# A change to a kernel

A Trainium2 kernel in raw Bass. Each change is traced through the code before it is run; then its result is given, and at the end why.

## The inputs

The reference program's inputs, by name, type and shape:

~~~text
L0_attn_x: float32 [4, 1024, 128]
L0_attn_log_A_diag: float32 [128, 16]
L0_attn_B_w: float32 [16, 128]
L0_attn_C_w: float32 [128, 16]
L0_attn_D_vec: float32 [128]
L0_ffn_ln1_w: float32 [128]
L0_ffn_ln1_b: float32 [128]
L0_ffn_ln2_w: float32 [128]
L0_ffn_ln2_b: float32 [128]
L0_ffn_conv_w: float32 [128, 1, 3]
L0_ffn_attn_w: float32 [128, 384]
L0_ffn_proj_w: float32 [128, 128]
L0_ffn_router_w: float32 [128, 4]
L0_ffn_expert_wv: float32 [4, 128, 1024]
L0_ffn_expert_proj: float32 [4, 512, 128]
~~~

## The kernel

This version passes the check below. Parts that the changes do not touch are left out, as marked.

~~~python
from contextlib import ExitStack
import numpy as np
import concourse.bass as bass
from concourse import mybir
F32 = mybir.dt.float32
BF16 = mybir.dt.bfloat16
U32 = mybir.dt.uint32
ALU = mybir.AluOpType
ACT = mybir.ActivationFunctionType
AX_X = mybir.AxisListType.X
P = 128
NB = 4
T = 1024
D = 128
S = 16
CH = 8
G = D * S // P
# ... lines 18 to 20 left out
KT = T // P
NE = 4
DFF = 512
FT = DFF // P
EPS = 1e-5
# ... lines 26 to 31 stand in the diff
SCALE = float(1.0 / np.sqrt(np.float32(HD)))
VC = 9
VW = 32
C_IDENT, C_MASKQ, C_MASKK = 0, P, 2 * P
C_COS, C_SIN = 3 * P, 3 * P + T
C_DS = C_SIN + T
C_DD = C_DS + S
C_PU = C_DD + 8
C_PI = C_PU + 1
C_CM = C_PI + CH
C_ONE = C_CM + CH
C_LOW = C_ONE + P
C_K = C_LOW + P
# ... lines 45 to 51 stand in the diff
    c[:, C_IDENT:C_IDENT + P] = np.eye(P)
    c[:, C_MASKQ:C_MASKQ + P] = np.where(n[None, :] > n[:, None], MASKED, 0.0)
    c[:, C_MASKK:C_MASKK + P] = np.where(n[:, None] > n[None, :], MASKED, 0.0)
    inv = (1.0 / 10000.0 ** (np.arange(0, HD, 2, dtype=np.float32) / HD)).astype(np.float32)
    freq = np.arange(T, dtype=np.float32)[None, :] * inv[:, None]
    d = n % HD
    c[:, C_COS:C_COS + T] = np.cos(freq)[d % (HD // 2)]
    c[:, C_SIN:C_SIN + T] = np.sin(freq)[d % (HD // 2)] * np.where(d < HD // 2, -1, 1)[:, None]
    c[:, C_DS:C_DS + S] = (n % S)[:, None] == np.arange(S)[None, :]
    c[:, C_DD:C_DD + 8] = (n // S)[:, None] == np.arange(8)[None, :]
    j = n // S
    r = np.arange(CH)
    c[:, C_PU] = -(CH - 1 - j)
    c[:, C_PI:C_PI + CH] = -np.maximum(r[None, :] - j[:, None], 0)
    c[:, C_CM:C_CM + CH] = r[None, :] >= j[:, None]
    c[:, C_ONE:C_ONE + P] = 1.0
    c[:, C_LOW:C_LOW + P] = n[:, None] < n[None, :]
    c[:, C_K:C_K + NB * KT] = P * np.arange(NB * KT)
# ... lines 70 to 75 stand in the diff
        self.eng, self.sem, self.base, self.n = eng, sem, 0, 0
    def done(self, ins):
        ins.then_inc(self.sem, 1)
        self.n += 1
    def sync(self):
        self.eng.wait_ge(self.sem, self.base + self.n)
    def link(self, ins):
        self.done(ins)
        self.sync()
# ... lines 85 to 103 left out
def place(n, heads, i):
    at = heads.index(i)
    per = 4 if n == 128 else 2 if n == 256 else 1
    return at // per, (at % per) * n
def layer_kernel(nc, const, x, log_a, b_w, c_w, d_vec, ln1_w, ln1_b, ln2_w, ln2_b, conv_w,
                 attn_w, proj_w, router_w, expert_wv, expert_proj, out):
    ctx = ExitStack()
    with ctx:
        def sb(name, shape, dt=F32):
            return ctx.enter_context(nc.sbuf_tensor(name, shape, dt))
        def sem(name):
            return ctx.enter_context(nc.semaphore(name))
        cst = sb("cst", [P, C_COS])
        small = sb("small", [P, C_ALL - C_DS])
        def con(at, n):
            return small[:, at - C_DS:at - C_DS + n]
        ident = cst[:, C_IDENT:C_IDENT + P]
        ident_b = sb("ident_b", [P, P], BF16)
        mask_q = sb("mask_q", [P, P], BF16)
        mask_k = sb("mask_k", [P, P], BF16)
        w_qkv = sb("w_qkv", [P, 3 * D])
        w_rot = sb("w_rot", [P, 2 * D])
        w_proj = sb("w_proj", [P, D])
        w_router = sb("w_router", [P, NE])
        vecs = sb("vecs", [P, 8])
        x1 = sb("x1", [P, NB, CH, D])
        v_all = sb("v_all", [P, NB, KT, NH, VC])
        o_all = sb("o_all", [P, NB, KT, D])
# ... lines 132 to 138 stand in the diff
                self.at = region
            def __call__(self, name, shape, dt=F32):
                size = int(np.prod(shape[1:])) * (2 if dt == BF16 else 4)
                t = nc.alloc_sbuf_tensor_at(name, shape, dt, offset=self.at)
                self.at += -(-size // 64) * 64
                assert self.at <= nc.sbuf_usable_end, (name, self.at)
                return t
        ra = Region()
        cos = ra("cos", [P, T])
        sin = ra("sin", [P, T])
# ... lines 149 to 188 left out
        pT = [rb(f"pT{n}", [P, T]) for n in range(4)]
# ... lines 190 to 194 left out
        m_part = [rb(f"m_part{j}", [32, P], BF16) for j in range(3)]
        rden = [rb(f"rden{n}", [P, 4, 4]) for n in range(2)]
        w_exp = rb("w_exp", [P, NE, WE])
        rc = Region()
# ... lines 199 to 205 stand in the diff
        hvc = [rc(f"hvc{u}", [P, 4, CH]) for u in range(2)]
        scc = [rc(f"scc{u}", [P, 4, CH]) for u in range(2)]
        lmax = [rc(f"lmax{u}", [P, CH]) for u in range(2)]
        pick = [rc(f"pick{u}", [P, CH, NE]) for u in range(2)]
        left = [rc(f"left{u}", [P, CH]) for u in range(2)]
        rowc = [rc(f"rowc{u}", [P, NE]) for u in range(2)]
        incl = [rc(f"incl{u}", [P, CH, NE]) for u in range(2)]
        offs = [rc(f"offs{u}", [P, NE]) for u in range(2)]
        rank = [rc(f"rank{u}", [P, CH]) for u in range(2)]
        count = rc("count", [P, NE])
        zero8 = rc("zero8", [P, CH])
# ... lines 217 to 222 stand in the diff
        jump_e = rc("jump_e", [P, NE])
        past = rc("past", [P, TILES, NE])
        past_j = rc("past_j", [P, TILES, NE])
# ... lines 226 to 245 stand in the diff
        s_weights = sem("weights_loaded")
        s_experts = sem("experts_loaded")
        s_set_act = sem("setup_act")
        s_set_dve = sem("setup_dve")
# ... lines 250 to 301 left out
        s_acc = [sem(f"acc_started{u}") for u in range(2)]
        s_varc = [sem(f"variance2_ready{u}") for u in range(2)]
        s_sdc = [sem(f"deviation2_ready{u}") for u in range(2)]
        s_zz = [sem(f"zz_ready{u}") for u in range(2)]
# ... lines 306 to 310 left out
        s_rp = [sem(f"ranks_ready{u}") for u in range(2)]
        s_dest = [sem(f"rows_chosen{u}") for u in range(2)]
        s_scat = [sem(f"tokens_scattered{u}") for u in range(2)]
        s_zfree = [sem(f"zz_free{u}") for u in range(2)]
# ... lines 315 to 332 stand in the diff
        block = ctx.enter_context(nc.Block())
        VC_CREDIT = ROPE_CREDIT = CAST3_CREDIT = 1
        STORED_CREDIT = 16
        MR_CREDIT, EX_CREDIT, PV_CREDIT, OC_CREDIT, OT_CREDIT = 2, 2, 4, 1, 2
        OTR_CREDIT, OUT_CREDIT, ZFREE_CREDIT, PK_CREDIT = 1, 16, 1, 1
        NMU, NEU = len(MAXU), len(EXPU)
        STAGE = 16 * 13
        MROW = 16 * 3
        HALF0 = sum(1 for e in EXPU if e[0] == 0)
        def tile_turn(k, slot):
            if isinstance(k, int):
                return 16 * (k // 4 + 1)
            return 4 * (k - slot) + 16
        @block.sync
        def _(sp):
            for dst, src in (
                (cst[:, :], const[:, 0:C_COS]), (small[:, :], const[:, C_DS:C_ALL]),
# ... lines 350 to 353 left out
            ):
                sp.dma_start(dst, src).then_inc(s_params, 16)
            for u in range(2):
                sp.dma_start(xt[u][:, :, :], x_v[u]).then_inc(s_x[u], 16)
            for dst, src in (
                (w_qkv[:, :], attn_w), (cos[:, :], const[:, C_COS:C_COS + T]),
                (sin[:, :], const[:, C_SIN:C_SIN + T]),
                (w_proj[:, :], proj_w), (w_router[:, :], router_w),
                (vecs[:, 0:1], ln1_w.rearrange("(d o) -> d o", o=1)),
                (vecs[:, 1:2], ln1_b.rearrange("(d o) -> d o", o=1)),
                (vecs[:, 2:3], ln2_w.rearrange("(d o) -> d o", o=1)),
                (vecs[:, 3:4], ln2_b.rearrange("(d o) -> d o", o=1)),
                (vecs[:, 4:7], conv_w.rearrange("c o k -> c (o k)")),
            ):
                sp.dma_start(dst, src).then_inc(s_weights, 16)
# ... lines 369 to 379 stand in the diff
                        for j, s, credit in ((0, s_cast1, 0), (1, s_cast2, 0), (2, s_cast3, CAST3_CREDIT)):
                            sp.wait_ge(s[k], 2 * i + u + 1 + credit)
                            dst = dram[2 * i + u].rearrange("h j d t -> j h d t")[j]
                            sp.dma_start(dst, part[k][j][:, :]
                                         ).then_inc(s_stored[k], 16)
            for k in range(2):
                sp.wait_ge(s_stored[k], 16 * 3 * NB + STORED_CREDIT)
            sp.wait_ge(s_clear, 2)
            def stage(b, g):
                q_g = q_parts[b].rearrange("h j d t -> (j d) h t")[:, 4 * g:4 * g + 4, :]
                k_g = k_parts[b].rearrange("h j d t -> (j d) h t")[:, 4 * g:4 * g + 4, :]
                for i in range(3):
                    sp.dma_start(qs[g][24 * i:24 * i + 24, :, :], q_g).then_inc(s_stage[g], 16)
                    for j in range(3):
                        at = 24 * i + 8 * j
                        sp.dma_start(ks[g][at:at + 8, :, :], k_g[8 * i:8 * i + 8]).then_inc(s_stage[g], 16)
                sp.dma_start(qs[g][96:99, :, :], zero3[:, :].unsqueeze(1).broadcast_to([3, 4, T])
                             ).then_inc(s_stage[g], 16)
            def max_rows(n, g):
                sp.wait_ge(s_mp, n + 1)
                for j in range(3):
                    sp.dma_start(qs[g][96 + j:97 + j, :, :], m_part[j][:, :]).then_inc(s_mrow, 16)
            for g in range(HG):
                stage(0, g)
                if g == 1:
                    for e in range(NE):
                        sp.dma_start(w_exp[:, e, 0:2 * DFF], expert_wv[e]).then_inc(s_experts, 16)
# ... lines 407 to 409 left out
            for g in range(HG):
                if g >= 1:
                    max_rows(g - 1, g - 1)
                if g >= 2:
                    sp.wait_ge(s_es, NEU * (g - 1))
                    stage(1, g - 2)
            with sp.Fori(1, NB - 1) as b:
                for g in range(HG):
                    max_rows(4 * b + g - 1, (g + 3) % 4)
                    sp.wait_ge(s_es, NEU * (4 * b + g - 1))
                    stage(b + 1 if g >= 2 else b, (g + 2) % 4)
            for g in range(HG):
                n = 4 * (NB - 1) + g
                max_rows(n - 1, (g + 3) % 4)
                if g < 2:
# ... lines 425 to 431 stand in the diff
            sp.wait_ge(s_tail, 16 * NE)
# ... lines 433 to 456 stand in the diff
        def _(pe):
            mm = nc.tensor.matmul
            def tp(out_, in_, k=P):
                return nc.tensor.transpose(out_, in_, ident[0:k, 0:k])
            pe.sem_inc(s_mr, MR_CREDIT)
            pe.sem_inc(s_ex, EX_CREDIT)
            for u in range(2):
                pe.sem_inc(s_vc[u], VC_CREDIT)
                pe.sem_inc(s_rope[u], ROPE_CREDIT)
            pe.sem_inc(s_oc, OC_CREDIT)
            for u in range(2):
                pe.sem_inc(s_rp[u], PK_CREDIT)
            pe.wait_ge(s_params, 16 * 8)
            tp(ps[:, 0, 0:S], bw_s[:, :], S).then_inc(s_set_pe, 1)
# ... lines 471 to 474 left out
            tp(ps[:, 2, G:2 * G], cw_g[:, :], G).then_inc(s_set_pe, 1)
# ... lines 476 to 558 left out
            def exp_unit(n, g, idx):
# ... lines 560 to 565 left out
                for h in heads:
                    bank, col = place(nq, heads, h)
                    first = col == 0
# ... lines 569 to 589 left out
            def turn_max(n, par):
                pe.wait_ge(s_mg, n + 1)
                tp(ps[0:32, MISC, 0:P], mx[par][:, :, :].rearrange("p h t -> p (h t)")).then_inc(s_mt, 1)
# ... lines 593 to 643 left out
            pe.wait_ge(s_on, 2 * 4 * NB - 1)
            turn_out(4 * NB - 1, 1)
            pe.wait_ge(s_on, 2 * 4 * NB)
            pe.wait_ge(s_experts, 16 * 2 * NE)
            with pe.Fori(0, 2) as i:
                for u in range(2):
                    pe.wait_ge(s_oin[u], i + 1)
                    for t in range(KT):
                        last = tp(ps[:, 4 * u + t // 4, (t % 4) * P:(t % 4 + 1) * P], o_in[u][:, t, :])
                    last.then_inc(s_otr[u], 1)
                for u in range(2):
                    pe.wait_ge(s_oca[u], i + 1)
                    for r in range(CH):
                        last = mm(ps[:, 4 * u + 2 + r // 4, (r % 4) * P:(r % 4 + 1) * P],
                                  ocT[u][:, :, r], w_proj[:, :], start=(r % 4 == 0), stop=True,
                                  skip_group_check=True)
                    last.then_inc(s_pj[u], 1)
# ... lines 661 to 667 stand in the diff
                    for r in range(CH):
                        last = mm(ps[:, 4 * u + 2, r * NE:(r + 1) * NE], h2T[u][:, r, :], w_router[:, :],
                                  start=(r == 0), stop=True, skip_group_check=True)
                    last.then_inc(s_lg[u], 1)
                for u in range(2):
                    pe.wait_ge(s_rc[u], i + 1)
                    mm(ps[:, 4 * u + 3, 0:NE], con(C_LOW, P), rowc[u][:, :], start=True, stop=True,
                       skip_group_check=True)
                    mm(ps[:, 4 * u + 3, NE:2 * NE], con(C_ONE, P), rowc[u][:, :], start=False, stop=True,
# ... lines 677 to 719 stand in the diff
        def _(act):
            A = nc.scalar.activation
            for k in range(2):
                act.sem_inc(s_stored[k], STORED_CREDIT)
            act.sem_inc(s_pv, PV_CREDIT)
            act.sem_inc(s_ot, OT_CREDIT)
            act.wait_ge(s_params, 16 * 8)
            A(lg_d[:, :], lg_d[:, :], ACT.Exp)
            A(lg_g[:, :], lg_g[:, :], ACT.Exp).then_inc(s_set_act, 1)
            act.wait_ge(s_set_dve, 2)
            A(pu[:, :], aT[:, :], ACT.Exp, scale=small[:, C_PU - C_DS:C_PU - C_DS + 1])
            for r in range(CH):
                at = C_PI - C_DS + r
# ... lines 733 to 737 left out
            with act.Fori(0, 2) as i:
                for u in range(2):
                    act.wait_ge(s_xtr[u], i + 1)
                    A(xT[u][:, 0:4, :], ps[:, 4 * u, :].rearrange("p (r c) -> p r c", c=P),
                      ACT.Copy).then_inc(s_xTa[u], 1)
                for m in range(2):
                    for u in range(2):
                        act.wait_ge(s_var[u], 2 * i + m + 1)
                        src = mv[u][:, :, 1] if m == 0 else sc[u][:, 3, :]
                        A(sc[u][:, 4 * m, :], src, ACT.Sqrt, bias=eps_t[:, 0:1]).then_inc(s_sd[u], 1)
# ... lines 748 to 755 left out
                for k in range(2):
                    for u in range(2):
# ... lines 758 to 760 left out
                        A(part[k][0][:, :], tq[k][:, :], ACT.Copy).then_inc(s_cast1[k], 1)
                        act.wait_ge(s_rest1[k], m + 1)
                        A(part[k][1][:, :], tr[k][:, :], ACT.Copy).then_inc(s_cast2[k], 1)
# ... lines 764 to 769 left out
            def negate_max(n, first=False):
# ... lines 771 to 773 left out
                A(m_neg[:, :], ps[0:32, 5, 0:P], ACT.Copy, scale=-1.0).then_inc(s_mn, 1)
            def copy_out(n, half):
# ... lines 776 to 778 left out
                A(oT[half][:, :], ps[:, 4, :], ACT.Copy).then_inc(s_oc, 1)
            def exps(n, max_n):
                for k, (half, j, q0, nq, heads) in enumerate(EXPU):
# ... lines 782 to 785 left out
                    if nq == 384:
                        src = ps[:, pair:pair + 2, 0:nq]
                        dst = pT[k % 4][:, 0:w].rearrange("p (h q) -> p h q", h=2)
                    else:
                        src = banks(pair, 2)[:, 0:w]
                        dst = pT[k % 4][:, 0:w]
                    A(dst, src, ACT.Exp, scale=SCALE).then_inc(s_ex, 1)
# ... lines 793 to 805 left out
            with act.Fori(0, 2) as i:
                for u in range(2):
                    act.wait_ge(s_otr[u], i + 1 + OTR_CREDIT)
                    A(ocT[u][:, :, :].rearrange("c p r -> c (p r)"), banks(4 * u, 2), ACT.Copy
                      ).then_inc(s_oca[u], 1)
                for u in range(2):
                    act.wait_ge(s_varc[u], i + 1)
                    A(scc[u][:, 0, :], mvc[u][:, :, 1], ACT.Sqrt, bias=eps_t[:, 0:1]).then_inc(s_sdc[u], 1)
                for u in range(2):
                    act.wait_ge(s_zt[u], i + 1)
                    A(h2T[u][:, :, :].rearrange("c r p -> c (r p)"), banks(4 * u, 2), ACT.Identity,
                      scale=vecs[:, 2:3], bias=vecs[:, 3:4]).then_inc(s_h2[u], 1)
            def turned(k, s2, first=False):
# ... lines 819 to 846 stand in the diff
                    A(scc[u][:, 0, :], mvc[u][:, :, 1], ACT.Sqrt, bias=eps_t[:, 0:1]).then_inc(s_sdc[u], 1)
        @block.vector
        def _(dve):
            V = nc.vector
            chain = Chain(dve, s_dve)
            for k in range(2):
                dve.sem_inc(s_cast3[k], CAST3_CREDIT)
            def merge_halves(to, stats, tmp):
                m0, m1, v0, v1 = (stats[:, :, c] for c in (1, 4, 2, 5))
                V.tensor_tensor(tmp[:, 0, :], m0, m1, ALU.add)
                V.tensor_tensor(tmp[:, 1, :], m0, m1, ALU.subtract)
                chain.link(V.tensor_tensor(tmp[:, 2, :], v0, v1, ALU.add))
                V.tensor_scalar(to[:, :, 0], tmp[:, 0, :], 0.5, None, ALU.mult)
                chain.link(V.scalar_tensor_tensor(out=tmp[:, 3, :], in0=tmp[:, 1, :], scalar=0.25,
                                                  in1=tmp[:, 1, :], op0=ALU.mult, op1=ALU.mult))
                return V.scalar_tensor_tensor(out=to[:, :, 1], in0=tmp[:, 2, :], scalar=1.0 / D,
                                              in1=tmp[:, 3, :], op0=ALU.mult, op1=ALU.add)
            V.memset(eps_t[:, :], EPS)
            V.memset(b_pad[:, :], 0.0)
            for u in range(2):
                V.memset(hT[u][:, 0:2], 0.0)
            V.memset(zero3[:, :], 0.0)
            V.memset(zrow[:, :], 0.0).then_inc(s_zrow, 1)
            dve.wait_ge(s_params, 16 * 8)
            V.tensor_copy(ident_b[:, :], ident)
            V.tensor_copy(mask_q[:, :], cst[:, C_MASKQ:C_MASKQ + P])
            V.tensor_copy(mask_k[:, :], cst[:, C_MASKK:C_MASKK + P])
            V.tensor_scalar(diag_d[:, :], ident, dv[:, 0:1], None, ALU.mult)
            V.tensor_copy(c_rep[:, :, :], cw_d[:, :].unsqueeze(1).broadcast_to([P, CH, S]))
            dve.wait_ge(s_set_act, 1)
            V.tensor_scalar(a_rep[:, :, :], lg_d[:, :].unsqueeze(1).broadcast_to([P, CH, S]),
                            RATE_MAX, None, ALU.min)
            chain.link(V.tensor_scalar(lg_g[:, :], lg_g[:, :], RATE_MAX, None, ALU.min))
            V.tensor_tensor(diag_d[:, :], diag_d[:, :], ident, ALU.add).then_inc(s_set_dve, 1)
# ... lines 881 to 896 left out
            for r in range(CH):
                at = C_CM - C_DS + r
# ... lines 899 to 905 left out
            with dve.Fori(0, 2) as i:
# ... lines 907 to 938 left out
                for u in range(2):
                    dve.wait_ge(s_hT[u], i + 1)
                    for k in range(3):
                        if k == 0:
                            ins = V.tensor_scalar(hc[u][:, :], hT[u][:, 0:T], vecs[:, 4:5], None, ALU.mult)
                        else:
                            ins = V.scalar_tensor_tensor(out=hc[u][:, :], in0=hT[u][:, k:T + k],
# ... lines 946 to 960 left out
            for k in range(2):
                dve.wait_ge(s_stored[k], 16 * 3 * NB + STORED_CREDIT)
# ... lines 963 to 982 left out
            def normalise(n, b, eg, half):
# ... lines 984 to 988 left out
                V.tensor_tensor(dst, o[:, :, :, 0:HD], rden[half][:, :, :].unsqueeze(3).broadcast_to([P, 4, 4, HD]),
                                ALU.mult).then_inc(s_on, 1)
# ... lines 991 to 1010 left out
            with dve.Fori(1, NB) as b:
# ... lines 1012 to 1015 left out
                assert chain.n == B_CHAIN, chain.n
            chain.base, chain.n = base + B_CHAIN * (NB - 1), 0
            step(None, None, 4 * NB - 2, NB - 1, 2, NB - 1)
            step(None, None, 4 * NB - 1, NB - 1, 3, NB - 1)
            normalise(4 * NB - 1, NB - 1, 3, 1)
            def moments(u, src):
                for r in range(CH):
# ... lines 1023 to 1038 stand in the diff
            with dve.Fori(0, 2) as i:
                chain.base, chain.n = base + C_CHAIN * i, 0
                for u in range(2):
                    dve.wait_ge(s_pj[u], i + 1)
                    V.tensor_tensor(x2[u][:, :, :], x1[:, 2 * i + u, :, :],
                                    banks(4 * u + 2, 2).rearrange("p (r d) -> p r d", d=D), ALU.add
                                    ).then_inc(s_x2[u], 1)
                for u in range(2):
# ... lines 1047 to 1053 stand in the diff
                    pk = pick[u]
                    chain.link(V.tensor_reduce(lmax[u][:, :], lg, AX_X, ALU.max))
                    chain.link(V.tensor_tensor(pk[:, :, :], lg, lmax[u][:, :].unsqueeze(2).broadcast_to([P, CH, NE]),
                                               ALU.is_ge))
                    chain.link(V.tensor_scalar(left[u][:, :], pk[:, :, 0], -1.0, 1.0, ALU.mult, ALU.add))
                    for e in range(1, NE):
                        chain.link(V.tensor_tensor(pk[:, :, e], pk[:, :, e], left[u][:, :], ALU.mult))
                        if e < NE - 1:
                            chain.link(V.tensor_tensor(left[u][:, :], left[u][:, :], pk[:, :, e], ALU.subtract))
                    V.tensor_reduce(rowc[u][:, :], pk[:, :, :].rearrange("p r e -> p e r"), AX_X, ALU.add
# ... lines 1064 to 1067 left out
                for u in range(2):
                    dve.wait_ge(s_rp[u], i + 1 + PK_CREDIT)
# ... lines 1070 to 1087 left out
            for e in range(1, NE):
                chain.link(V.tensor_tensor(cum_e[:, e:e + 1], cum_e[:, e:e + 1], cum_e[:, e - 1:e], ALU.add))
            V.tensor_scalar(jump_e[:, :], tiles_e[:, :], -float(P), float(REGION), ALU.mult, ALU.add)
            chain.link(V.tensor_tensor(past[:, :, :], con(C_TI, TILES).unsqueeze(2).broadcast_to([P, TILES, NE]),
                                       cum_e[:, :].unsqueeze(1).broadcast_to([P, TILES, NE]), ALU.is_ge))
            chain.link(V.tensor_tensor(past_j[:, :, :], past[:, :, :],
                                       jump_e[:, :].unsqueeze(1).broadcast_to([P, TILES, NE]), ALU.mult))
            V.tensor_reduce(tile_f[:, 0, :], past[:, :, :], AX_X, ALU.add)
            chain.link(V.tensor_reduce(tile_f[:, 1, :], past_j[:, :, :], AX_X, ALU.add))
# ... lines 1097 to 1125 stand in the diff
            F_CHAIN = 8
            base = chain.base + chain.n
# ... lines 1128 to 1141 stand in the diff
            G_ = nc.gpsimd
            for u in range(2):
                pool.sem_inc(s_otr[u], OTR_CREDIT)
                pool.sem_inc(s_out[u], OUT_CREDIT)
                pool.sem_inc(s_zfree[u], ZFREE_CREDIT)
            G_.memset(ones[:, :], 1.0).then_inc(s_pool, 1)
            G_.memset(v_all[:, :, :, :, :].rearrange("p b t h c -> p (b t h c)"), 1.0).then_inc(s_pool, 1)
            pool.wait_ge(s_weights, 16 * 10)
            for k in range(2):
                w = w_qkv[:, k * D:(k + 1) * D].rearrange("c (h a d) -> c h a d", a=2, d=HD // 2)
                r = w_rot[:, k * D:(k + 1) * D].rearrange("c (h a d) -> c h a d", a=2, d=HD // 2)
                G_.tensor_copy(r[:, :, 0, :], w[:, :, 1, :])
                G_.tensor_copy(r[:, :, 1, :], w[:, :, 0, :])
            pool.wait_ge(s_set_act, 2)
            G_.tensor_copy(decay[:, :, :], ph[:, CH - 1, :].unsqueeze(2).broadcast_to([P, G, P])
                           ).then_inc(s_pool, 1)
            pool.wait_ge(s_pool, 3)
            G_.memset(decay[:, :, 0:1], 0.0).then_inc(s_set_pool, 1)
            with pool.Fori(0, 2) as i:
# ... lines 1161 to 1165 left out
                for k in range(2):
                    for u in range(2):
                        m = 2 * i + u
                        pool.wait_ge(s_rope[u], 2 * i + k + 1 + ROPE_CREDIT)
                        G_.tensor_tensor(tq[k][:, :], tq[k][:, :], tr[k][:, :], ALU.add).then_inc(s_sum[k], 1)
# ... lines 1171 to 1178 left out
            for k in range(2):
                pool.wait_ge(s_stored[k], 16 * 3 * NB + STORED_CREDIT)
# ... lines 1181 to 1185 left out
            G_.memset(vs[1][:, :, :, :].rearrange("p t h c -> p (t h c)"), 0.0).then_inc(s_clear, 1)
# ... lines 1187 to 1191 left out
            def max_parts(n, first=False):
# ... lines 1193 to 1195 left out
                G_.tensor_tensor(m_part[0][:, :], m_neg[:, :], ones[:, :], ALU.mult).then_inc(s_mpc, 1)
                pool.wait_ge(s_mpc, 3 * n + 1)
                G_.tensor_tensor(m_res[:, :], m_neg[:, :], m_part[0][:, :], ALU.subtract).then_inc(s_mpc, 1)
                pool.wait_ge(s_mpc, 3 * n + 2)
                G_.tensor_tensor(m_part[1][:, :], m_res[:, :], ones[:, :], ALU.mult).then_inc(s_mpc, 1)
                pool.wait_ge(s_mpc, 3 * n + 3)
                G_.tensor_tensor(m_part[2][:, :], m_res[:, :], m_part[1][:, :], ALU.subtract).then_inc(s_mp, 1)
# ... lines 1203 to 1215 left out
            with pool.Fori(0, 2) as i:
                for u in range(2):
                    pool.wait_ge(s_otr[u], i + OTR_CREDIT)
                    pool.wait_ge(s_on, 2 * 4 * NB)
                    G_.tensor_copy(o_in[u][:, :, :], o_all[:, 2 * i + u, :, :]).then_inc(s_oin[u], 1)
                for u in range(2):
                    pool.wait_ge(s_x2[u], i + 1)
                    pool.wait_ge(s_on, 2 * 4 * NB)
                    G_.tensor_tensor(x1[:, 2 * i + u, :, :], x1[:, 2 * i + u, :, :], x2[u][:, :, :], ALU.add
                                     ).then_inc(s_acc[u], 1)
                for u in range(2):
                    pool.wait_ge(s_on, 2 * 4 * NB)
                    pool.wait_ge(s_dest[u], i + 1)
                    for r in range(CH):
                        G_.indirect_dma_start(
                            out=h_sorted, out_offset=bass.IndirectOffsetOnAxis(ap=dest_now[u][:, r:r + 1], axis=0),
                            in_=zz[u][:, r, :], in_offset=None).then_inc(s_scat[u], 16)
                for u in range(2):
                    pool.wait_ge(s_scat[u], 16 * CH * (i + 1))
                    pool.sem_inc(s_zfree[u], 1)
# ... lines 1236 to 1265 stand in the diff
_OUTS = [((NB, T, D), "float32")]
def kernel(**inputs):
    import numpy as _np
    import concourse.bacc as _bacc
# ... lines 1270 to 1283 left out
~~~

## The check

Each version is built for the chip and then run in the instruction-level simulator with its race detector on. The run must end, and the outputs must be finite and agree with the reference within bounds. A version can fail by a data race, a semaphore race, a deadlock, NaN or inf, wrong values, a read of memory that it has not written, or a refusal by the build. The simulator fills memory that was never written with NaN and refuses most reads of bytes that still belong to an earlier tile.

## Change 1, to the kernel above

~~~diff
--- before.py
+++ after.py
@@ -26,6 +26,7 @@
 TILES = NB * KT + NE
 REGION = NB * T + P
 ROWS = NE * REGION + NE * P
+DI = D + 1
 WE = 2 * DFF + FT * D
 MASKED = -1e30
 RATE_MAX = 1e4
@@ -45,7 +46,9 @@
 C_TI = C_K + NB * KT
 C_ER = C_TI + TILES
 C_P = C_ER + NE
-C_ALL = C_P + 1
+C_ID = C_P + 1
+C_IDZ = C_ID + NB * CH
+C_ALL = C_IDZ + 2 * NE
 def constants():
     c = np.zeros((P, C_ALL), np.float32)
     n = np.arange(P)
@@ -70,6 +73,9 @@
     c[:, C_TI:C_TI + TILES] = np.arange(TILES)
     c[:, C_ER:C_ER + NE] = REGION * np.arange(NE) - 1
     c[:, C_P] = n
+    c[:, C_ID:C_ID + NB * CH] = (np.arange(NB)[None, :, None] * T + CH * n[:, None, None]
+                                 + np.arange(CH)[None, None, :]).reshape(P, NB * CH)
+    c[:, C_IDZ:C_IDZ + 2 * NE] = NB * T + n[:, None] + P * np.arange(2 * NE)[None, :]
     return c
 class Chain:
     def __init__(self, eng, sem):
@@ -132,7 +138,6 @@
         eps_t = sb("eps_t", [P, 1])
         ones = sb("ones", [32, P])
         zero3 = sb("zero3", [3, T], BF16)
-        zrow = sb("zrow", [P, D])
         region = nc.sbuf_base + 64 - nc.sbuf_base % 64
         class Region:
             def __init__(self):
@@ -199,7 +204,7 @@
         o_in = [rc(f"o_in{u}", [P, KT, D]) for u in range(2)]
         ocT = [rc(f"ocT{u}", [P, P, CH]) for u in range(2)]
         x2 = [rc(f"x2{u}", [P, CH, D]) for u in range(2)]
-        zz = [rc(f"zz{u}", [P, CH, D]) for u in range(2)]
+        zz = [rc(f"zz{u}", [P, CH, DI]) for u in range(2)]
         h2T = [rc(f"h2T{u}", [P, CH, P]) for u in range(2)]
         stc = [rc(f"stc{u}", [P, CH, 6]) for u in range(2)]
         mvc = [rc(f"mvc{u}", [P, CH, 2]) for u in range(2)]
@@ -217,6 +222,7 @@
         dest = rc("dest", [P, NB, CH], U32)
         dest_now = [rc(f"dest_now{u}", [P, CH], U32) for u in range(2)]
         tail = rc("tail", [P, NE], U32)
+        zrow = rc("zrow", [P, 2 * NE, DI])
         above = rc("above", [P, NE, NB * KT])
         tiles_e = rc("tiles_e", [P, NE])
         cum_e = rc("cum_e", [P, NE])
@@ -226,20 +232,22 @@
         tile_f = rc("tile_f", [P, 2, TILES])
         tile_expert = rc("tile_expert", [P, TILES], U32)
         tile_row = rc("tile_row", [P, TILES], U32)
-        h_row = [rc(f"h_row{k}", [P, D]) for k in range(4)]
+        h_row = [rc(f"h_row{k}", [P, DI]) for k in range(4)]
         hT_t = [rc(f"hT_t{k}", [P, P]) for k in range(2)]
-        w_st = [rc(f"w_st{k}", [P, WE]) for k in range(2)]
-        gate = [rc(f"gate{k}", [P, FT, P]) for k in range(2)]
-        act_v = [rc(f"act_v{k}", [P, FT, P]) for k in range(2)]
+        gate = [rc(f"gate{k}", [P, DFF]) for k in range(2)]
+        act_v = [rc(f"act_v{k}", [P, DFF]) for k in range(2)]
+        act_T = [rc(f"act_T{k}", [P, FT, P]) for k in range(2)]
         y_row = [rc(f"y_row{k}", [P, D]) for k in range(4)]
+        y_id = [rc(f"y_id{k}", [P, 1], U32) for k in range(4)]
+        yg = [rc(f"yg{u}", [P, CH, D]) for u in range(2)]
         assert rc.at <= rb.at - 4 * NE * WE
         ps = ctx.enter_context(nc.psum_tensor("ps", [P, 8, 512], F32))
         def banks(a, n):
             return ps[:, a:a + n, :].rearrange("p a c -> p (a c)")
         q_parts = nc.dram_tensor("q_parts", (NB, NH, 3, HD, T), BF16, kind="Internal").ap()
         k_parts = nc.dram_tensor("k_parts", (NB, NH, 3, HD, T), BF16, kind="Internal").ap()
-        h_sorted = nc.dram_tensor("h_sorted", (ROWS, D), F32, kind="Internal").ap()
-        y_sorted = nc.dram_tensor("y_sorted", (ROWS, D), F32, kind="Internal").ap()
+        h_sorted = nc.dram_tensor("h_sorted", (ROWS, DI), F32, kind="Internal").ap()
+        y_rows = nc.dram_tensor("y_rows", (NB * T + 2 * NE * P, D), F32, kind="Internal").ap()
         x_v = x.rearrange("b (p r) d -> b p r d", r=CH)
         out_v = out.rearrange("b (p r) d -> b p r d", r=CH)
         s_params = sem("params_loaded")
@@ -315,18 +323,21 @@
         s_plan = sem("tiles_planned")
         s_tail = sem("tails_cleared")
         s_zrow = sem("zeros_ready")
+        s_ysc = sem("expert_out_released")
+        s_id = sem("token_numbers_kept")
+        s_aT = sem("activations_transposed")
+        s_aTc = sem("activations_turned")
         s_zero = sem("spare_rows_cleared")
         s_hrow = [sem(f"tokens_loaded{k}") for k in range(4)]
         s_tT = sem("tokens_transposed")
         s_hTt = sem("tokens_turned")
-        s_wst = sem("expert_weights_copied")
         s_gv = sem("gate_value_ready")
         s_sg = sem("gate_silu_ready")
         s_av = sem("activations_ready")
         s_yy = sem("expert_out_ready")
         s_yr = sem("expert_out_copied")
         s_yst = [sem(f"expert_out_stored{k}") for k in range(4)]
-        s_yg = [sem(f"expert_out_gathered{u}") for u in range(2)]
+        s_yg = [sem(f"expert_out_loaded{u}") for u in range(2)]
         s_fin = [sem(f"sum_ready{u}") for u in range(2)]
         s_res = [sem(f"result_ready{u}") for u in range(2)]
         s_out = [sem(f"result_stored{u}") for u in range(2)]
@@ -369,11 +380,6 @@
             for u in range(2):
                 sp.wait_ge(s_xtr[u], 1)
                 sp.dma_start(xt[u][:, :, :], x_v[2 + u]).then_inc(s_x[u], 16)
-            sp.wait_ge(s_zrow, 1)
-            sp.dma_start(h_sorted[NE * REGION:ROWS, :].rearrange("(k p) d -> p k d", p=P),
-                         zrow[:, :].unsqueeze(1).broadcast_to([P, NE, D])).then_inc(s_zero, 16)
-            sp.dma_start(y_sorted.rearrange("(k p) d -> p k d", p=P),
-                         zrow[:, :].unsqueeze(1).broadcast_to([P, ROWS // P, D])).then_inc(s_zero, 16)
             with sp.Fori(0, 2) as i:
                 for k, dram in ((0, q_parts), (1, k_parts)):
                     for u in range(2):
@@ -425,7 +431,10 @@
                     sp.wait_ge(s_es, NEU * (n - 1))
                     stage(NB - 1, g + 2)
             max_rows(4 * NB - 1, 3)
-            sp.wait_ge(s_zero, 16 * 2)
+            sp.wait_ge(s_zrow, 1)
+            sp.dma_start(h_sorted[NE * REGION:ROWS, :].rearrange("(e p) d -> p e d", p=P),
+                         zrow[:, NE:2 * NE, :]).then_inc(s_zero, 16)
+            sp.wait_ge(s_zero, 16)
             sp.wait_ge(s_plan, 1)
             for u in range(2):
                 sp.wait_ge(s_scat[u], 16 * 2 * CH)
@@ -433,24 +442,27 @@
             def load_tile(k, slot, wait=True):
                 if wait:
                     sp.wait_ge(s_tT, k - 3)
+                    sp.wait_ge(s_id, k - 3)
                 row = sp.value_load(tile_row[0:1, bass.ds(k, 1)], min_val=0, max_val=ROWS - P)
                 sp.dma_start(h_row[slot][:, :], h_sorted[bass.ds(row, P), :]).then_inc(s_hrow[slot], 16)
-            def store_tile(k, slot):
-                sp.wait_ge(s_yr, k + 1)
-                row = sp.value_load(tile_row[0:1, bass.ds(k, 1)], min_val=0, max_val=ROWS - P)
-                sp.dma_start(y_sorted[bass.ds(row, P), :], y_row[slot][:, :]).then_inc(s_yst[slot], 16)
             for k in range(4):
                 load_tile(k, k, wait=False)
-            with sp.Fori(0, TILES // 4 - 1) as m:
+            with sp.Fori(1, TILES // 4) as m:
                 for j in range(4):
-                    load_tile(4 * m + 4 + j, j)
-                    store_tile(4 * m + j, j)
-            for j in range(4):
-                store_tile(TILES - 4 + j, j)
+                    load_tile(4 * m + j, j)
+            for k in range(4):
+                sp.wait_ge(s_yst[k], tile_turn(TILES - 4 + k, k))
+            for i in range(2):
+                for u in range(2):
+                    b = 2 * i + u
+                    if i > 0:
+                        sp.wait_ge(s_fin[u], i)
+                    sp.dma_start(yg[u][:, :, :], y_rows[b * T:(b + 1) * T, :].rearrange("(p r) d -> p r d", r=CH)
+                                 ).then_inc(s_yg[u], 16)
             with sp.Fori(0, 2) as i:
                 for u in range(2):
                     sp.wait_ge(s_res[u], i + 1)
-                    sp.dma_start(out_v[2 * i + u], zz[u][:, :, :]).then_inc(s_out[u], 16)
+                    sp.dma_start(out_v[2 * i + u], zz[u][:, :, 0:D]).then_inc(s_out[u], 16)
             for u in range(2):
                 sp.wait_ge(s_out[u], 32 + OUT_CREDIT)
         @block.tensor
@@ -661,7 +673,7 @@
                 for u in range(2):
                     pe.wait_ge(s_zz[u], i + 1)
                     for r in range(CH):
-                        last = tp(ps[:, 4 * u + r // 4, (r % 4) * P:(r % 4 + 1) * P], zz[u][:, r, :])
+                        last = tp(ps[:, 4 * u + r // 4, (r % 4) * P:(r % 4 + 1) * P], zz[u][:, r, 0:D])
                     last.then_inc(s_zt[u], 1)
                 for u in range(2):
                     pe.wait_ge(s_h2[u], i + 1)
@@ -677,43 +689,58 @@
                        skip_group_check=True).then_inc(s_rp[u], 1)
             for u in range(2):
                 pe.wait_ge(s_dest[u], 2)
-            def turn_tile(k, s4, s2):
+            HBANK, YBANK = 6, 7
+            def expert(k):
+                return pe.value_load(tile_expert[0:1, bass.ds(k, 1)], min_val=0, max_val=NE - 1)
+            def turn_tile(k, s4):
                 pe.wait_ge(s_hrow[s4], tile_turn(k, s4))
-                tp(ps[:, 4 + s2, 0:P], h_row[s4][:, :]).then_inc(s_tT, 1)
+                if not isinstance(k, int) or k > 0:
+                    pe.wait_ge(s_hTt, k)
+                tp(ps[:, HBANK, 0:P], h_row[s4][:, 0:D]).then_inc(s_tT, 1)
             def up(k, s2, first=False):
+                e = expert(k)
                 pe.wait_ge(s_hTt, k + 1)
-                pe.wait_ge(s_wst, k + 1)
                 if not first:
                     pe.wait_ge(s_av, k - 1)
                 for v in range(2):
-                    for f in range(FT):
-                        last = mm(ps[:, 2 * s2 + v, f * P:(f + 1) * P], w_st[s2][:, v * DFF + f * P:v * DFF + (f + 1) * P],
-                                  hT_t[s2][:, :], start=(f == 0), stop=True, skip_group_check=True)
-                    last.then_inc(s_gv, 1)
-            def down(k, s2, first=False):
+                    mm(ps[:, 2 * s2 + v, :], hT_t[s2][:, :], w_exp[:, e, v * DFF:(v + 1) * DFF],
+                       start=True, stop=True).then_inc(s_gv, 1)
+            def turn_activations(k, s2, first=False):
                 pe.wait_ge(s_av, k + 1)
                 if not first:
-                    pe.wait_ge(s_yr, k - 1)
+                    pe.wait_ge(s_aTc, k - 1)
                 for f in range(FT):
-                    last = mm(ps[:, 6 + s2, 0:D], act_v[s2][:, f, :], w_st[s2][:, 2 * DFF + f * D:2 * DFF + (f + 1) * D],
+                    last = tp(ps[:, 4 + s2, f * P:(f + 1) * P], act_v[s2][:, f * P:(f + 1) * P])
+                last.then_inc(s_aT, 1)
+            def down(k, s2, first=False):
+                e = expert(k)
+                pe.wait_ge(s_aTc, k + 1)
+                if not first:
+                    pe.wait_ge(s_yr, k)
+                for f in range(FT):
+                    at = 2 * DFF + f * D
+                    last = mm(ps[:, YBANK, 0:D], act_T[s2][:, f, :], w_exp[:, e, at:at + D],
                               start=(f == 0), stop=(f == FT - 1))
                 last.then_inc(s_yy, 1)
-            turn_tile(0, 0, 0)
-            up(0, 0, first=True)
-            turn_tile(1, 1, 1)
-            def work(k, j, start=2):
+            def work(k, j, start=4):
                 up(k, j % 2, first=(start < 2))
-                turn_tile(k + 1, (j + 1) % 4, (j + 1) % 2)
-                down(k - 1, (j + 1) % 2, first=(start < 3))
-            work(1, 1, 1)
-            work(2, 2, 2)
-            work(3, 3, 3)
+                if start > 0:
+                    turn_activations(k - 1, (j + 1) % 2, first=(start < 3))
+                turn_tile(k + 1, (j + 1) % 4)
+                if start > 1:
+                    down(k - 2, j % 2, first=(start < 3))
+            turn_tile(0, 0)
+            for k in range(4):
+                work(k, k, k)
             with pe.Fori(1, TILES // 4 - 1) as m:
                 for j in range(4):
-                    work(4 * m + j, j, 4)
+                    work(4 * m + j, j)
             for j in range(3):
-                work(TILES - 4 + j, j, 4)
+                work(TILES - 4 + j, j)
             up(TILES - 1, 1)
+            turn_activations(TILES - 2, 0)
+            down(TILES - 3, 1)
+            turn_activations(TILES - 1, 1)
             down(TILES - 2, 0)
             down(TILES - 1, 1)
         @block.scalar
@@ -819,28 +846,35 @@
                 act.wait_ge(s_tT, k + 1)
                 if not first:
                     act.wait_ge(s_gv, 2 * (k - 1))
-                A(hT_t[s2][:, :], ps[:, 4 + s2, 0:P], ACT.Identity, scale=vecs[:, 2:3], bias=vecs[:, 3:4]
+                A(hT_t[s2][:, :], ps[:, 6, 0:P], ACT.Identity, scale=vecs[:, 2:3], bias=vecs[:, 3:4]
                   ).then_inc(s_hTt, 1)
             def silu(k, s2, first=False):
                 act.wait_ge(s_gv, 2 * k + 1)
                 if not first:
                     act.wait_ge(s_av, k - 1)
-                A(gate[s2][:, :, :], ps[:, 2 * s2, :].rearrange("p (f t) -> p f t", t=P), ACT.Silu
-                  ).then_inc(s_sg, 1)
+                A(gate[s2][:, :], ps[:, 2 * s2, :], ACT.Silu).then_inc(s_sg, 1)
+            def activations_turned(k, s2, first=False):
+                act.wait_ge(s_aT, k + 1)
+                if not first:
+                    act.wait_ge(s_yy, k - 1)
+                A(act_T[s2][:, :, :].rearrange("p f t -> p (f t)"), ps[:, 4 + s2, :], ACT.Copy
+                  ).then_inc(s_aTc, 1)
+            def work(k, j, start=4):
+                silu(k, j % 2, first=(start < 2))
+                if start > 0:
+                    activations_turned(k - 1, (j + 1) % 2, first=(start < 3))
+                turned(k + 1, (j + 1) % 2, first=(start < 1))
             turned(0, 0, first=True)
-            silu(0, 0, first=True)
-            turned(1, 1, first=True)
-            for k in range(1, 4):
-                silu(k, k % 2, first=(k < 2))
-                turned(k + 1, (k + 1) % 2)
+            for k in range(4):
+                work(k, k, k)
             with act.Fori(1, TILES // 4 - 1) as m:
                 for j in range(4):
-                    silu(4 * m + j, j % 2)
-                    turned(4 * m + j + 1, (j + 1) % 2)
-            for k in range(TILES - 4, TILES):
-                silu(k, k % 2)
-                if k < TILES - 1:
-                    turned(k + 1, (k + 1) % 2)
+                    work(4 * m + j, j)
+            for j in range(3):
+                work(TILES - 4 + j, j)
+            silu(TILES - 1, 1)
+            activations_turned(TILES - 2, 0)
+            activations_turned(TILES - 1, 1)
             with act.Fori(0, 2) as i:
                 for u in range(2):
                     act.wait_ge(s_varc[u], 2 + i + 1)
@@ -1023,16 +1057,17 @@
                     last = V.bn_stats(stc[u][:, r, :], src[:, r, :])
                 chain.link(last)
                 merge_halves(mvc[u], stc[u], hvc[u]).then_inc(s_varc[u], 1)
-            def normal(u, src, count_, free, signal):
-                dve.wait_ge(s_sdc[u], count_)
-                dve.wait_ge(s_varc[u], count_)
+            def normal(u, src, turn, signal):
+                dve.wait_ge(s_sdc[u], turn)
+                dve.wait_ge(s_varc[u], turn)
                 chain.link(V.reciprocal(scc[u][:, 1, :], scc[u][:, 0, :]))
-                free()
                 for r in range(CH):
-                    last = V.tensor_scalar(zz[u][:, r, :], src[:, r, :], mvc[u][:, r, 0:1],
+                    last = V.tensor_scalar(zz[u][:, r, 0:D], src[:, r, :], mvc[u][:, r, 0:1],
                                            scc[u][:, 1, r:r + 1], ALU.subtract, ALU.mult)
                 last.then_inc(signal, 1)
             V.memset(zero8[:, :], 0.0)
+            chain.link(V.memset(zrow[:, :, :], 0.0))
+            V.tensor_copy(zrow[:, :, D:DI].bitcast(U32), con(C_IDZ, 2 * NE).unsqueeze(2)).then_inc(s_zrow, 1)
             chain.link(V.memset(count[:, :], 0.0))
             C_CHAIN = 36
             base = chain.base + chain.n
@@ -1047,7 +1082,10 @@
                     dve.wait_ge(s_x2[u], i + 1)
                     moments(u, x2[u])
                 for u in range(2):
-                    normal(u, x2[u], i + 1, lambda: dve.wait_ge(s_zfree[u], i + ZFREE_CREDIT), s_zz[u])
+                    dve.wait_ge(s_zfree[u], i + ZFREE_CREDIT)
+                    V.tensor_copy(zz[u][:, :, D:DI].bitcast(U32), con(C_ID, NB * CH).rearrange(
+                        "p (b r o) -> p b r o", r=CH, o=1)[:, 2 * i + u, :, :])
+                    normal(u, x2[u], i + 1, s_zz[u])
                 for u in range(2):
                     dve.wait_ge(s_lg[u], i + 1)
                     lg = ps[:, 4 * u + 2, 0:CH * NE].rearrange("p (r e) -> p r e", e=NE)
@@ -1097,29 +1135,34 @@
             V.tensor_scalar(tile_expert[:, :], tile_f[:, 0, :], float(NE - 1), None, ALU.min)
             V.scalar_tensor_tensor(out=tile_row[:, :], in0=con(C_TI, TILES), scalar=float(P), in1=tile_f[:, 1, :],
                                    op0=ALU.mult, op1=ALU.add).then_inc(s_plan, 1)
-            def weigh_values(k, s2):
+            def weigh_values(k, s2, first=False):
                 dve.wait_ge(s_gv, 2 * k + 2)
                 dve.wait_ge(s_sg, k + 1)
-                V.tensor_tensor(act_v[s2][:, :, :], ps[:, 2 * s2 + 1, :].rearrange("p (f t) -> p f t", t=P),
-                                gate[s2][:, :, :], ALU.mult).then_inc(s_av, 1)
+                if not first:
+                    dve.wait_ge(s_aT, k - 1)
+                V.tensor_tensor(act_v[s2][:, :], ps[:, 2 * s2 + 1, :], gate[s2][:, :], ALU.mult
+                                ).then_inc(s_av, 1)
+            def keep_numbers(k, s4, first=False):
+                dve.wait_ge(s_hrow[s4], tile_turn(k, s4))
+                if not first:
+                    dve.wait_ge(s_yst[s4], tile_turn(k, s4) - 16)
+                V.tensor_copy(y_id[s4][:, :], h_row[s4][:, D:DI].bitcast(U32)).then_inc(s_id, 1)
             def copy_y(k, s4, first=False):
                 dve.wait_ge(s_yy, k + 1)
                 if not first:
                     dve.wait_ge(s_yst[s4], tile_turn(k, s4) - 16)
-                V.tensor_copy(y_row[s4][:, :], ps[:, 6 + s4 % 2, 0:D]).then_inc(s_yr, 1)
-            weigh_values(0, 0)
-            for k in range(1, 4):
-                weigh_values(k, k % 2)
-                copy_y(k - 1, k - 1, first=True)
-            weigh_values(4, 0)
-            copy_y(3, 3, first=True)
-            for k in range(5, 8):
-                weigh_values(k, k % 2)
-                copy_y(k - 1, (k - 1) % 4)
+                V.tensor_copy(y_row[s4][:, :], ps[:, 7, 0:D]).then_inc(s_yr, 1)
+            for k in range(8):
+                weigh_values(k, k % 2, first=(k < 2))
+                keep_numbers(k, k % 4, first=(k < 4))
+                if k > 1:
+                    copy_y(k - 2, (k - 2) % 4, first=(k - 2 < 4))
             with dve.Fori(2, TILES // 4) as m:
                 for j in range(4):
                     weigh_values(4 * m + j, j % 2)
-                    copy_y(4 * m + j - 1, (j + 3) % 4)
+                    keep_numbers(4 * m + j, j)
+                    copy_y(4 * m + j - 2, (j + 2) % 4)
+            copy_y(TILES - 2, 2)
             copy_y(TILES - 1, 3)
             for u in range(2):
                 dve.wait_ge(s_acc[u], 2)
@@ -1128,14 +1171,15 @@
             with dve.Fori(0, 2) as i:
                 chain.base, chain.n = base + F_CHAIN * i, 0
                 for u in range(2):
-                    dve.wait_ge(s_yg[u], 16 * CH * (i + 1))
-                    V.tensor_tensor(x2[u][:, :, :], x2[u][:, :, :], x1[:, 2 * i + u, :, :], ALU.add
+                    dve.wait_ge(s_yg[u], 16 * (i + 1))
+                    V.tensor_tensor(x2[u][:, :, :], yg[u][:, :, :], x1[:, 2 * i + u, :, :], ALU.add
                                     ).then_inc(s_fin[u], 1)
                 for u in range(2):
                     dve.wait_ge(s_fin[u], i + 1)
                     moments(u, x2[u])
                 for u in range(2):
-                    normal(u, x2[u], 2 + i + 1, lambda: dve.wait_ge(s_out[u], 16 * i + OUT_CREDIT), s_res[u])
+                    dve.wait_ge(s_out[u], 16 * i + OUT_CREDIT)
+                    normal(u, x2[u], 2 + i + 1, s_res[u])
                 assert chain.n == F_CHAIN, chain.n
         @block.gpsimd
         def _(pool):
@@ -1236,30 +1280,16 @@
             pool.wait_ge(s_plan, 1)
             for e in range(NE):
                 G_.indirect_dma_start(out=h_sorted, out_offset=bass.IndirectOffsetOnAxis(ap=tail[:, e:e + 1], axis=0),
-                                      in_=zrow[:, :], in_offset=None).then_inc(s_tail, 16)
-            def copy_weights(k, s2, first=False):
-                if not first:
-                    pool.wait_ge(s_yy, k - 1)
-                e = pool.value_load(tile_expert[0:1, bass.ds(k, 1)], min_val=0, max_val=NE - 1)
-                G_.tensor_copy(w_st[s2][:, :], w_exp[:, e, :]).then_inc(s_wst, 1)
-            for k in range(4):
-                copy_weights(k, k % 2, first=(k < 2))
-            with pool.Fori(1, TILES // 4) as m:
+                                      in_=zrow[:, e, :], in_offset=None).then_inc(s_tail, 16)
+            def scatter_tile(k, s4):
+                pool.wait_ge(s_id, k + 1)
+                pool.wait_ge(s_yr, k + 1)
+                pool.sem_inc(s_ysc, 1)
+                G_.indirect_dma_start(out=y_rows, out_offset=bass.IndirectOffsetOnAxis(ap=y_id[s4][:, 0:1], axis=0),
+                                      in_=y_row[s4][:, :], in_offset=None).then_inc(s_yst[s4], 16)
+            with pool.Fori(0, TILES // 4) as m:
                 for j in range(4):
-                    copy_weights(4 * m + j, j % 2)
-            for k in range(4):
-                pool.wait_ge(s_yst[k], tile_turn(TILES - 4 + k, k))
-            for u in range(2):
-                pool.wait_ge(s_acc[u], 2)
-            for i in range(2):
-                for u in range(2):
-                    if i > 0:
-                        pool.wait_ge(s_res[u], i)
-                    for r in range(CH):
-                        G_.indirect_dma_start(
-                            out=x2[u][:, r, :], out_offset=None, in_=y_sorted,
-                            in_offset=bass.IndirectOffsetOnAxis(ap=dest[:, 2 * i + u, r:r + 1], axis=0)
-                        ).then_inc(s_yg[u], 16)
+                    scatter_tile(4 * m + j, j)
 _INS = ["L0_attn_x", "L0_attn_log_A_diag", "L0_attn_B_w", "L0_attn_C_w", "L0_attn_D_vec", "L0_ffn_ln1_w",
         "L0_ffn_ln1_b", "L0_ffn_ln2_w", "L0_ffn_ln2_b", "L0_ffn_conv_w", "L0_ffn_attn_w", "L0_ffn_proj_w",
         "L0_ffn_router_w", "L0_ffn_expert_wv", "L0_ffn_expert_proj"]
~~~

### Trace

1. The hunks, in order.
- Constants: `DI` = 129; `C_ID` (32 columns) and `C_IDZ` (8 columns) join `small`.
- `zrow` moves into region `rc` as [P, 8, 129]; `zz`, `h_row`, `h_sorted` widen to 129; `w_st` goes; `act_T`, `y_id`, `yg`, `y_rows` are new.
- Semaphores `s_ysc`, `s_id`, `s_aT`, `s_aTc` come; `s_wst` goes.
- SP: the early zero fills go; a late fill of the spare `h_sorted` rows; `load_tile` waits on `s_id`; `yg` loads replace the tile stores.
- PE: banks 0-3 for up, 4-5 for activation transposes, 6 for token transposes, 7 for down; `w_exp[:, e, ...]` by register.
- ACT: `activations_turned`. DVE: `zrow` memset, id columns, `keep_numbers`, `yg` in the final sum.
- POOL: `scatter_tile` replaces weight copies and gathers.

2. Space in `rc`, per partition. Removed: `w_st` 2 × 6144 = 12288. Added: `zz` 2 × 64, `zrow` 4160, `h_row` 4 × 64, `act_T` 4096, `y_id` 256, `yg` 8192, total 17088. Net +4800 bytes. The limit `rb.at - 4 * NE * WE` depends on lines left out, so the total cannot be formed.

3. Who increments `s_zrow`, and how often? The new line `V.tensor_copy(zrow[:, :, D:DI]...).then_inc(s_zrow, 1)` takes effect after attention. The old setup line `V.memset(zrow[:, :], 0.0).then_inc(s_zrow, 1)` is printed in the DVE block outside every hunk, so it remains. `zrow[:, :]` on the 3-D tensor names the whole tensor. `s_zrow` therefore goes to 1 in DVE's setup and to 2 after attention.

4. What does the setup memset overwrite? `zrow` now lies in `rc`, which starts at the same `region` as `ra`. The printed allocations before it are `o_in` 8192, `ocT` 8192, `x2` 8192, `zz` 8320, `h2T` 8192 and small tiles, so it starts past byte 41088. `cos` and `sin` cover bytes 0-8191, so those loads are not hit. The remaining `ra` tiles (lines 149-188) are left out, so no overlap is claimed. The memset precedes `dve.wait_ge(s_params, 16 * 8)`.

5. Which increment meets `sp.wait_ge(s_zrow, 1)`? The wait now stands after `max_rows(4 * NB - 1, 3)`, and the setup increment met it long before. SP's last wait ahead of it is `sp.wait_ge(s_mp, 16)`, raised by POOL's `max_parts(15)`. At that point the exps of unit 15 cannot have started, since they need the `s_mrow` DMAs SP has just issued. DVE still has `step(..., 4 * NB - 1, ...)` and `normalise(4 * NB - 1, ...)` to run before `V.memset(zrow[:, :, :], 0.0)`. So the DMA from `zrow[:, NE:2 * NE, :]` issues with no dependence on the second memset or on the id copy.

6. Is the pair ordered the other way, read before rewrite? SP waits on `s_zero` for its own DMA. Before its late writes of `zrow`, DVE has no printed wait on `s_zero`, nor on anything SP raises after it; the `s_mrow` increments belong to DMAs issued before the fill. The DMA's read of `zrow` and DVE's two writes of `zrow` are unordered on every schedule. In addition, those bytes alias attention-phase regions, and the id column `C_IDZ` is not yet in place when the read runs. The wait value 1 has one possible meeting increment, because DVE issues the setup one first, so the fault shows at the memory and not at the semaphore.

7. Two readings of the first report exist. If `rb` tiles overlap `zrow`'s bytes and were written during attention, the read is either a race with those writers or a read of another tile's bytes. `rc.at <= rb.at - 4 * NE * WE` places `rc` wholly inside `rb`'s span, so such overlap is likely, though the tile is in left-out lines. Without such a report, DVE's memset meets the unordered DMA read, which is a data race from printed lines alone.

8. POOL's tail scatter reads `zrow[:, e, :]` after `pool.wait_ge(s_plan, 1)`. `s_plan` is raised by DVE after `chain.link(V.memset(zrow...))` and many later linked instructions, so this reader follows both writes.

9. Id column of `zz`. Trip i = 0 waits `s_zfree[u] >= 1` (credit), trip 1 waits for 2, after `s_scat[u] >= 128`. The copy precedes `chain.link(V.reciprocal(...))` and the `s_zz` increment; the scatter waits `s_dest[u]`, later still. The chain count is unchanged in the loop, as the copy is unlinked. The values reach at most 4096 + 127 + 896 = 5119, exact in fp32, and `y_rows` has 4096 + 1024 = 5120 rows.

10. PE pipeline, TILES = 36. `turn_tile(0)`; `work(0)`: up 0, turn 1; `work(1)`: up 1, activations 0, turn 2; `work(2)`: up 2, activations 1, turn 3, down 0; `work(3)`: activations 2 waits `s_aTc >= 1`, down 1 waits `s_yr >= 1`. The loop covers 4-31, then 32-34 end with turn 35, activations 33, down 32. The tail adds up 35, activations 34 and 35, down 33-35. Each count reaches 36. Bank 6: `pe.wait_ge(s_hTt, k)` follows ACT's read of tile k−1. Bank 7: `pe.wait_ge(s_yr, k)` follows the copy of k−1. Banks 4-5: `s_aTc >= k - 1` follows the copy of k−2.

11. A cycle? ACT `work(k)`: silu k, activations_turned k−1 (needs `s_aT >= k`, `s_yy >= k - 2`, from down k−3 in PE `work(k-1)`), turned k+1. DVE at k: weigh k, keep k, copy k−2. PE down k−2 needs copy k−3, issued in DVE trip k−1. `keep_numbers(4, 0)` waits `s_yst[0] >= 16`: scatter 0 needs `s_id >= 1` and `s_yr >= 1`, both from DVE trips 0 and 2. `load_tile(4)` waits `s_tT >= 1` and `s_id >= 1`. Every wait points backwards in time.

12. `tile_turn` with a register k: `copy_y(4m + j - 2, (j + 2) % 4)` at m = 2, j = 0 gives k = 6, slot 2, 4 × 4 + 16 − 16 = 16, the scatter of tile 2. `weigh_values` rewrites `act_v` after `s_aT >= k - 1` and reads bank 2·s2+1 after `s_gv >= 2k + 2`; both hold.

13. Final stage. SP waits `s_yst[k] >= 144` for all four slots, then loads `yg`; the second loads wait `s_fin[u] >= 1`. One DMA per trip gives 16, 32, matching `16 * (i + 1)`. The removed POOL waits on `s_acc` and `s_res` guarded `x2`; DVE now writes `x2` itself after `dve.wait_ge(s_acc[u], 2)`. The register index `w_exp[:, e, ...]` is now the moving operand of a matmul; the Trainium skill does not say whether the build takes it. `s_ysc` has no waiter among the printed lines.

14. Weighing. The expert pipeline closes on its waits. The leftover setup increment of `s_zrow` lets SP's fill read `zrow` while attention is still running, unordered with DVE's memset and id copy, on every schedule. It comes before any expert-stage effect, such as garbage ids steering the scatter. A stale-tile report at the same read ranks second, a build refusal over space or the register operand third. The expected first failure is a data race on `zrow`.

Verdict before the run: it fails with a data race (chance of passing: 6 in 100).

### Result

The version read memory that it had not written, or went out of bounds.

~~~text
RuntimeError: Attempt to read data for sbuf tensor zrow_171 (id: 144) accessed memory that's potentially conflicting with
  - ks1_110 (line 147, 
~~~

## Trying a fix

Steps 3, 5 and 7 found this: the leftover setup increment releases the spare-row fill. The message, cut after "line 147", names `zrow_171` (id 144) as the tensor read, and `ks1_110`, whose line that number is, as owner. Only the late `zrow` writes may raise `s_zrow`.

~~~diff
--- before.py
+++ after.py
@@ -901,5 +901,4 @@
                 V.memset(hT[u][:, 0:2], 0.0)
             V.memset(zero3[:, :], 0.0)
-            V.memset(zrow[:, :], 0.0).then_inc(s_zrow, 1)
             dve.wait_ge(s_params, 16 * 8)
             V.tensor_copy(ident_b[:, :], ident)
~~~

With one increment of `s_zrow` left, SP's fill follows DVE's full late memset and its number copy, and `ks1` is no longer in use then. DVE needs nothing that SP issues after that wait, so no cycle arises. `zero3` loses the increment behind it, but later DVE signals reach SP before staging. The expert stage has not run yet: a hidden race in its scatters or a left-out tile under `zrow` is the remaining risk. Chance of passing: 80 in 100.

The patched version failed with a data race.

~~~text
RaceCondition: Single-core race (core 0)
WRITE(x21_138) without proper synchronization with prior op READ(x21_138) which is DVE instruction #1241, but this WRITE is only synchronized with DVE instructions through #1240.
Prior Instruction I-8035 : DVE TensorScalarPtr wait:S[dve_step]>=R[DVE_tmp_8032] out=[dt.float32@zz1_140_set:[[1032, 128], [1, 128]]] in=[dt.float32@x21_138_set:[[1024, 128], [1, 128]], dt.float32@mvc1_146_set:[[16, 128], [1, 1]], dt.float32@scc1_150_set+8:[[32, 128], [1, 1]]] op0=AluOpType.subtract reverse0=False op1=AluOpType.mult reverse1=False apply_transpose=False is_tensor_scalar_addr=False is_scalar_tensor_tensor=False is_tensor_tensor_scan=False negate_second_output=False 
[cut]
~~~

### A second try, on top of the first

The first fault is gone: the read of `zrow` now passes, and a race that it hid shows. The message names a READ of `x21`, that is `x2[1]`, by DVE #1241; prior instruction I-8035 has offsets zero into `zz1` and +8 into `scc1`, so it is r = 0 of `normal` for u = 1. It waits on `dve_step`, and the write is ordered only through #1240. The write is cut off; by the code it is the final loop's `V.tensor_tensor(x2[u]...)` in trip 1. Its wait on `s_yg[1]` leads back only to `s_fin[1]`, raised before `normal`. The change moved this write from POOL's gathers, which waited for `s_res`, to DVE. `x2[0]` is covered by the links of u = 1. DVE must see `s_res[1]`; waits at the body's end need no credit.

~~~diff
--- before.py
+++ after.py
@@ -1180,4 +1180,6 @@
                     dve.wait_ge(s_out[u], 16 * i + OUT_CREDIT)
                     normal(u, x2[u], 2 + i + 1, s_res[u])
+                for u in range(2):
+                    dve.wait_ge(s_res[u], i + 1)
                 assert chain.n == F_CHAIN, chain.n
         @block.gpsimd
~~~

Each trip raises `s_res[u]` once, on its r = 7 instruction, so `i + 1` is met exactly, and all eight reads of `x2[u]` precede trip 1's write. SP's waits on `s_res` keep their counts, the next increment follows both waits in DVE's order, and `F_CHAIN` stays 8. No cycle is possible, since DVE waits on work already issued. The run had reached the final stage, so only the last trip's stores and the comparison of values remain unseen. Chance of passing: 88 in 100.

The patched version passed the check.

The passing run confirms both repairs together. The patched version was not run on a chip. The patch cures both faults and gives up no part of the change. The wait on `s_res[0]` adds nothing, as DVE raises `s_res[1]` later. "DVE needs nothing that SP issues after that wait" is false: `keep_numbers` waits on `s_hrow`. The late memset simply precedes those waits. Trip 1's moments and normalisation were also unseen before this run.

## Why change 1 failed

The check states the first rule: most reads of bytes last written under another tile's name are refused, and that falls at the read, before a later memset can form a racing pair. In the original kernel `zrow` had its own `sb("zrow", [P, D])` allocation, so the setup zeros survived. A chip would probably be harmed too: the spare `h_sorted` rows would likely carry key bytes as token numbers into `scatter_tile` (not run).

The second rule is that program order on DVE does not satisfy the race detector: a write over bytes that an earlier instruction reads needs a wait or an explicit drain that covers that read's completion. Whether a chip would meet this second fault, a write behind a read on one in-order engine, is not shown by the runs. Before the change `pool.wait_ge(s_res[u], i)` ahead of the gathers, and DVE's wait on `s_yg[u]` after them, gave that order.

The trace in hindsight. Steps 3, 5 and 6 found the first cause. Step 14 ranked its two reports in the wrong order. Step 7 called the overlap with `rb` tiles "likely", yet step 14 concluded "A stale-tile report at the same read ranks second". It assumed a race report would come first without putting the events in order. Step 5 had already shown that DVE still has `step(..., 4 * NB - 1, ...)` and `normalise(4 * NB - 1, ...)` ahead, so the read precedes the memset it would race with. The first question was whose name those bytes carried at the read.

Step 13 passed over the second fault. It said that the removed POOL waits on `s_acc` and `s_res` guarded `x2`, but named a replacement for `s_acc` alone. For `x2[0]` the links of u = 1 gave the order, but nothing replaced `s_res[1]` between the reads of `x2[1]` in one trip's `normal` and the next trip's write, and the patched version had to add it. The counts +4800 bytes, 41088, 5119 and 144 hold on recount.

To carry over. When a tile moves into an aliased region, list every increment of its ready semaphore, old setup lines included. If a stale increment releases a read early, first ask which tile last wrote those bytes, because that refusal comes at the read, ahead of a race with a later write. When waits are removed with the work they guarded, find for each hazard they covered the wait that now gives the order, whether it already stands or must be added, even where reader and writer now share an engine.
